# A change to a kernel

A Trainium2 kernel in raw Bass. Each change is traced through the code before it is run; then its result is given, and at the end why.

## The inputs

From the reference program:

~~~python
kernel_name = 'mk_conv_preact_d1_conv_nchw128_r2_c775bd'
_drawn_inputs = setup_inputs
def setup_inputs(seed: int=0):
    np.random.seed(seed)
    _w = jnp.asarray
    def _rec_inputs():
        import jax
        import jax.numpy as jnp
        _gk = jax.random.key(seed)
        x = -0.0002091 + 1 * jax.random.normal(jax.random.fold_in(_gk, 1), (32, 64, 56, 56), jnp.float32)
        return x
    x = _rec_inputs()
    def _L0_conv_setup():
        import jax, jax.numpy as jnp
        import numpy as np
        from jax import lax
        BN_EPS = 1e-05
        W_BITS = 8
        def quantize_weight(w, bits):
            qmax = 2.0 ** (bits - 1) - 1.0
            scale = jnp.max(jnp.abs(w)) / qmax
            wq = jnp.round(w / scale) * scale
            return w + lax.stop_gradient(wq - w)
        def conv3x3(x, w, b):
            y = lax.conv_general_dilated(x, w, window_strides=(1, 1), padding=((1, 1), (1, 1)), dimension_numbers=('NCHW', 'OIHW', 'NCHW'))
            return y + b[None, :, None, None]
        def batchnorm(x, gamma, beta):
            mu = jnp.mean(x, axis=(0, 2, 3), keepdims=True)
            var = jnp.var(x, axis=(0, 2, 3), keepdims=True)
            xhat = (x - mu) * lax.rsqrt(var + BN_EPS)
            return gamma[None, :, None, None] * xhat + beta[None, :, None, None]
        key = jax.random.key(seed)
        ks = jax.random.split(key, 5)
        N, C, H, W = (32, 64, 56, 56)
        x = jax.random.normal(ks[0], (N, C, H, W), dtype=jnp.float32)
        w1 = jax.random.normal(ks[1], (C, C, 3, 3), dtype=jnp.float32) * 0.05
        b1 = jax.random.normal(ks[2], (C,), dtype=jnp.float32) * 0.01
        w2 = jax.random.normal(ks[3], (C, C, 3, 3), dtype=jnp.float32) * 0.05
        b2 = jax.random.normal(ks[4], (C,), dtype=jnp.float32) * 0.01
        return {'x': x, 'w1': w1, 'b1': b1, 'gamma1': jnp.ones((C,), jnp.float32), 'beta1': jnp.zeros((C,), jnp.float32), 'w2': w2, 'b2': b2, 'gamma2': jnp.ones((C,), jnp.float32), 'beta2': jnp.zeros((C,), jnp.float32)}
    _L0_conv_all = _L0_conv_setup()
    _L0_conv_in = {k: v for k, v in _L0_conv_all.items() if k in ('w1', 'b1', 'gamma1', 'beta1', 'w2', 'b2', 'gamma2', 'beta2')}
    del _L0_conv_all
    return {'x': x, 'L0_conv_w1': _L0_conv_in['w1'], 'L0_conv_b1': _L0_conv_in['b1'], 'L0_conv_gamma1': _L0_conv_in['gamma1'], 'L0_conv_beta1': _L0_conv_in['beta1'], 'L0_conv_w2': _L0_conv_in['w2'], 'L0_conv_b2': _L0_conv_in['b2'], 'L0_conv_gamma2': _L0_conv_in['gamma2'], 'L0_conv_beta2': _L0_conv_in['beta2']}
def setup_inputs(seed=0):
    import zlib
    import numpy as np
    out = dict(_drawn_inputs(seed))
    spreads = {'L0_conv_gamma1': (1.0, 0.2),
     'L0_conv_beta1': (0.0, 0.1),
     'L0_conv_gamma2': (1.0, 0.2),
     'L0_conv_beta2': (0.0, 0.1)}
    factors = {}
    for name, (base, spread) in spreads.items():
        noise = np.random.default_rng([zlib.crc32(name.encode()), seed]).standard_normal(out[name].shape)
        drawn = base * np.exp(spread * noise) if base else spread * noise
        out[name] = jnp.asarray(drawn.astype(out[name].dtype))
    for name, factor in factors.items():
        out[name] = (out[name] * factor).astype(out[name].dtype)
    return out
~~~

## The kernel

This version passes the check below. Parts that the changes do not touch are left out, as marked.

~~~python
from contextlib import ExitStack
import concourse.bass as bass
from concourse import mybir
F32 = mybir.dt.float32
F16 = mybir.dt.float16
BF16 = mybir.dt.bfloat16
U32 = mybir.dt.uint32
ALU = mybir.AluOpType
ACT = mybir.ActivationFunctionType
AX = mybir.AxisListType
P = 128
GN_EPS = 1e-5
BN_EPS = 1e-5
QMAX = 127.0
ROUND = 12582912.0
GN_SCALE = 512.0
GN_GAIN = GN_SCALE * 2.0 ** 0.5
BN_SCALE = 64.0
def conv_block_kernel(nc, x, w1, b1, g1, be1, w2, b2, g2, be2, out):
    NIMG, C, H, W = x.shape
    assert C == 64 and H == 56 and W == 56 and NIMG == 32
    NP = NIMG // 2
    PIX = H * W
    J = H // 2
    KB = J + 1
    AREA = 2 * KB * W
    RB = 7
    CH = RB * W
    NQ = J // RB
    NT = C * 9
    RES = 13
    SPILL = NP - RES
    LEAD = 2
    NJ = 2
    NPC = 4
    BUF = (0, 1, 2, 1)
    GN_CHUNK = 8 * W
    NGN = PIX // GN_CHUNK
    PAIR2 = [*range(SPILL, NP), *range(SPILL)]
    SLOT2 = [t + SPILL if t < RES - SPILL else t - (RES - SPILL) for t in range(NP)]
    PAIR3 = [*range(2 * SPILL, NP), *range(2 * SPILL)]
    SLOT3 = [*range(2 * SPILL, RES), *range(2 * SPILL), *range(2 * SPILL, 3 * SPILL)]
    ACT_MADE = [(t, j) for t in range(3) for j in range(1, 4)]
    SUMMED = {(t, q) for t in range(4, 13) for q in (0, 2, 3)} | {(13, 0), (13, 2), (14, 0), (14, 2),
                                                                 (15, 0), (15, 1), (15, 2)}
    BN_PLAN = {4: [(0, 0)], 5: [(0, 1), (4, 1)], 6: [(0, 2), (0, 3), (5, 1)], 7: [(1, 0), (6, 1)],
               8: [(1, 1), (1, 2), (7, 1)], 9: [(1, 3), (2, 0), (8, 1)], 10: [(2, 1), (2, 2), (9, 1)],
               11: [(2, 3), (10, 1)], 12: [(3, 0), (11, 1)], 13: [(3, 1), (12, 1)],
               14: [(3, 2), (3, 3), (13, 1), (13, 3)], 15: [(14, 1), (14, 3), (15, 3)]}
    BN_ORDER = [[r for t in sorted(BN_PLAN) for r in BN_PLAN[t]], [(t, q) for t in range(NP) for q in range(NQ)]]
    BN_GROUPS = ((16, 29, 30), (16, 32, 48, 63, 64))
    assert sorted([*SUMMED, *BN_ORDER[0]]) == BN_ORDER[1]
    SPILL_AT = (6, 8, 10)
    with ExitStack() as ctx:
        def sb(name, shape, dt):
            return ctx.enter_context(nc.sbuf_tensor(name, shape, dt))
        def psum(name, shape, dt):
            return ctx.enter_context(nc.psum_tensor(name, shape, dt))
        def sem(name):
            return ctx.enter_context(nc.semaphore(name))
        y1_spill = nc.dram_tensor("y1_spill", [SPILL, P, AREA], F32, kind="Internal").ap()
        y2_spill = nc.dram_tensor("y2_spill", [SPILL, P, PIX], F32, kind="Internal").ap()
# ... lines 63 to 65 left out
        used = 0
        def part(n):
            nonlocal used
            used += n
            assert used <= AREA
            return xa[:, used - n:used]
        wraw = [part(NT)[0:C], part(NT)[0:C]]
        wq = [part(NT // 2).bitcast(BF16)[0:C].rearrange("o (t i) -> o t i", t=9) for _ in range(2)]
        identf = part(C)[0:C]
        identb = part(C // 2).bitcast(BF16)[0:C]
        wabsb = part(P)[0:C]
        par_rows = part(P)[0:32]
        ones = part(P)
        idx = part(32)
        idxt = part(32)
        eye = part(32)
        neg_half = part(1)
        pos_round = part(1)[0:C]
        ysums = part(2 * len(SUMMED)).rearrange("p (k n) -> p k n", k=2)
        ytotal = part(2)
        squares = part(CH).bitcast(BF16).rearrange("p (s m) -> p s m", s=2)
        neg_round = part(1)[0:C]
        wmat = [sb(f"wmat{n}", [P, 9, C], BF16) for n in (1, 2)]
        bn_avg = sb("bn_avg", [P, P], F32)
        par = sb("par", [P, 6], F32)
        wabs = sb("wabs", [P, 2], F32)
        wstat = sb("wstat", [P, 4], F32)
        qscale = sb("qscale", [P, 2], F32)
        evac_scale = sb("evac_scale", [P, 2], F32)
        pow2 = sb("pow2", [P, 2], F32)
        pabs = sb("pabs", [P, 2], F32)
# ... lines 97 to 113 left out
        conv_ps = psum("conv_ps", [P, 3, 2, 512], F32)
        stat_ps = psum("stat_ps", [P, 512], F32)
        wt_ps = psum("wt_ps", [P, 2 * 512], BF16)
# ... lines 117 to 123 left out
        params_spread = sem("params_spread")
        params_ready = sem("params_ready")
# ... lines 126 to 132 left out
        wmat_ready = sem("wmat_ready")
# ... lines 134 to 146 left out
        direct_act = [sem(f"direct_act{n}") for n in (1, 2)]
        hi_ready = [sem(f"hi_ready{n}") for n in (1, 2)]
        lo_ready = [sem(f"lo_ready{n}") for n in (1, 2)]
        round_done = [sem(f"round_done{n}") for n in (1, 2)]
        evacuated = [sem(f"evacuated{n}") for n in (1, 2)]
        bn_seen = [sem(f"bn_seen{n}") for n in (1, 2)]
        half_taken = [sem(f"half_taken{n}") for n in (1, 2)]
        half_seen = [sem(f"half_seen{n}") for n in (1, 2)]
        bn_step = [sem(f"bn_step{n}") for n in (1, 2)]
        bn_sums = [sem(f"bn_sums{n}") for n in (1, 2)]
        bn_combined = [sem(f"bn_combined{n}") for n in (1, 2)]
        bn_chain = [sem(f"bn_chain{n}") for n in (1, 2)]
        bn_var_ready = [sem(f"bn_var_ready{n}") for n in (1, 2)]
        bn_sd_ready = [sem(f"bn_sd_ready{n}") for n in (1, 2)]
        bn_coef_ready = [sem(f"bn_coef_ready{n}") for n in (1, 2)]
        halo_done = sem("halo_done")
        y1_spilled = [sem(f"y1_spilled{n}") for n in range(SPILL)]
        y1_loaded = [sem(f"y1_loaded{n}") for n in range(SPILL)]
        y2_spilled = [sem(f"y2_spilled{n}") for n in range(SPILL)]
        y2_loaded = [sem(f"y2_loaded{n}") for n in range(SPILL)]
        skip_coef = sem("skip_coef")
        x3_loaded = [sem(f"x3_loaded{b}") for b in range(3)]
        u_ready = sem("u_ready")
        sum_ready = sem("sum_ready")
        out_ready = sem("out_ready")
        first_stored = [sem(f"first_stored{n}") for n in range(SPILL)]
        out_stored = sem("out_stored")
        A1, B1, A2 = bn_w[:, 0, 8:9], bn_w[:, 0, 9:10], bn_w[:, 1, 8:9]
        def pair_view(t, i):
            return t[2 * i:2 * i + 2].rearrange("n c h w -> (n c) (h w)")
        def piece(ap, ph, j):
            flat = lambda a: a.rearrange("p s r w -> p s (r w)")
            if ph == 0:
                v = ap[:, 0:2 * (J - 1) * W].rearrange("p (s r w) -> p s r w", s=2, w=W)
                first, stop = ((0, 9), (9, 16), (16, 23), (23, J - 1))[j]
                return [flat(v[:, :, first:stop])] + ([ap[:, 2 * (J - 1) * W:PIX]] if j == 3 else [])
            v = ap.rearrange("p (s r w) -> p s r w", s=2, w=W)
            first, stop = ((0, 10), (10, 17), (17, 24), (24, KB))[j]
            return [flat(v[:, :, first:stop])]
        def whole(ap, ph):
            return ap[:, 0:PIX] if ph == 0 else ap
        def slot_of(ph, t):
            return slots[:, (t % RES) if ph == 0 else SLOT2[t]]
        def hi_of(t):
            return split[:, t % 2, 0]
        def lo_of(t):
            return split[:, t % 2, 1]
        def round_rows(slot, ph, q):
            if ph == 0:
                v = slot.rearrange("p (s m) -> p s m", s=2)[:, :, W:]
            else:
                v = slot[:, 0:PIX].rearrange("p (s m) -> p s m", s=2)
            return v[:, :, q * CH:(q + 1) * CH]
        x3_buffers = [xa[:, 0:PIX]] + [
            split[:, k].rearrange("p h a -> p (h a)").bitcast(F32)[:, 0:PIX] for k in range(2)]
        spread_ps = stat_ps[:, 0:C]
        params_ps = wt_ps[:, NT:NT + 12].bitcast(F32)
        combined_ps = stat_ps[:, C + 8:C + 10]
        block = ctx.enter_context(nc.Block())
        @block.sync
        def _(sp):
            rows = 16 * W
            for n in range(4):
                stop = min(PIX, (n + 1) * rows)
                sp.dma_start(slots[:, 0, n * rows:stop], pair_view(x, 0)[:, n * rows:stop]).then_inc(x0_loaded[n], 16)
            for t in range(1, RES - 1):
                sp.dma_start(slots[:, t, 0:PIX], pair_view(x, t)).then_inc(x_loaded[t], 16)
            sp.wait_ge(lo_ready[0], NQ + 1)
            sp.dma_start(slots[:, RES - 1, 0:PIX], pair_view(x, RES - 1)).then_inc(x_loaded[RES - 1], 16)
            for t in range(NP):
                s = t % RES
                v = slots[:, s].rearrange("p (s r w) -> p s r w", s=2, w=W)
                sp.wait_ge(evacuated[0], NQ * (t + 1))
                if t >= 1:
                    sp.wait_ge(halo_done, 32 * t)
                sp.dma_start(v[C:P, :, 0, :], v[0:C, :, J, :]).then_inc(halo_done, 16)
                sp.dma_start(v[0:C, :, 0, :], v[C:P, :, 1, :]).then_inc(halo_done, 16)
                if t in SPILL_AT:
                    n = SPILL_AT.index(t)
                    sp.wait_ge(bn_seen[0], BN_ORDER[0].index((n, NQ - 1)) + 1)
                    sp.dma_start(y1_spill[n], slots[:, n]).then_inc(y1_spilled[n], 16)
                if t - 1 in SPILL_AT:
                    n = SPILL_AT.index(t - 1)
                    sp.wait_ge(y1_spilled[n], 16)
                    sp.dma_start(slots[:, n, 0:PIX], pair_view(x, RES + n)).then_inc(x_loaded[RES + n], 16)
            for t in range(SPILL):
                sp.wait_ge(evacuated[1], NQ * (t + 1))
                sp.dma_start(y2_spill[t], slots[:, SLOT2[t], 0:PIX]).then_inc(y2_spilled[t], 16)
                if t == 0:
                    sp.wait_ge(lo_ready[1], NQ)
                    sp.dma_start(x3_buffers[0], pair_view(x, PAIR3[0])).then_inc(x3_loaded[0], 16)
                sp.wait_ge(bn_seen[1], NQ * (t + 1))
                sp.wait_ge(y2_spilled[t], 16)
                sp.dma_start(slots[:, SLOT2[NP - SPILL + t]], y1_spill[t]).then_inc(y1_loaded[t], 16)
            sp.wait_ge(round_done[1], NQ * (NP - 1))
            sp.dma_start(x3_buffers[1], pair_view(x, PAIR3[1])).then_inc(x3_loaded[1], 16)
            sp.wait_ge(round_done[1], NQ * NP)
            sp.dma_start(x3_buffers[2], pair_view(x, PAIR3[2])).then_inc(x3_loaded[2], 16)
            for u in range(NP):
                dst, src = pair_view(out, PAIR3[u]), slots[:, SLOT3[u], 0:PIX]
                stored = first_stored[u] if u < SPILL else out_stored
                for k in range(4):
                    if u > 0 and k < 3:
                        continue
                    cols = slice(k * PIX // 4, (k + 1) * PIX // 4) if u == 0 else slice(0, PIX)
                    sp.wait_ge(out_ready, 4 * u + k + 1)
                    sp.dma_start(dst[:, cols], src[:, cols]).then_inc(stored, 16)
                if u + 3 < NP:
                    sp.dma_start(x3_buffers[u % 3], pair_view(x, PAIR3[u + 3])).then_inc(x3_loaded[u % 3], 16)
                if SPILL <= u < 2 * SPILL:
                    n = u - SPILL
                    sp.wait_ge(first_stored[n], 64 if n == 0 else 16)
                    sp.dma_start(slots[:, SLOT3[NP - SPILL + n], 0:PIX], y2_spill[n]).then_inc(y2_loaded[n], 16)
            sp.wait_ge(out_stored, 16 * (NP - SPILL))
        @block.gpsimd
        def _(pool):
            def evacuation_scale(n):
                pool.wait_ge(qscale_ready, n + 1)
                nc.gpsimd.tensor_scalar(evac_scale[:, n:n + 1], qscale[:, n:n + 1],
                                        1.0 / (GN_SCALE, BN_SCALE)[n], None, ALU.mult).then_inc(evac_scale_ready, 1)
                pool.wait_ge(evac_scale_ready, n + 1)
# ... lines 268 to 285 left out
            STEPS = 7
# ... lines 287 to 310 left out
        def _(sc):
            sc.dma_start(wraw[0], w1.rearrange("o i a b -> o (i a b)")).then_inc(weights_loaded[0], 16)
            for r, v in enumerate((b1, g1, be1, b2, g2, be2)):
                sc.dma_start(par_rows[r:r + 1].rearrange("r (h c) -> r h c", h=2),
                             v.rearrange("(r c) -> r c", r=1).unsqueeze(1).to_broadcast([1, 2, C])).then_inc(params_loaded, 16)
            sc.dma_start(wraw[1], w2.rearrange("o i a b -> o (i a b)")).then_inc(weights_loaded[1], 16)
            def affine(ph, t):
                if ph == 0:
                    return ACT.Identity, gn_b_all[:, t:t + 1], gn_s_all[:, t:t + 1]
                return ACT.Relu, B1, A1
            def wait_source(ph, t):
                if ph == 0:
                    sc.wait_ge(gn_coef_ready, t + 1)
                elif t >= NP - SPILL:
                    sc.wait_ge(y1_loaded[t - (NP - SPILL)], 16)
                else:
                    sc.wait_ge(halo_done, 32 * (PAIR2[t] + 1))
            def hi_whole(ph, t):
                func, bias, scale = affine(ph, t)
                wait_source(ph, t)
                nc.scalar.activation(whole(hi_of(t), ph), whole(slot_of(ph, t), ph), func, bias=bias,
                                     scale=scale).then_inc(hi_ready[ph], NQ)
            def hi_piece(ph, t, j):
                func, bias, scale = affine(ph, t)
                if j == 0:
                    wait_source(ph, t)
                for h, a in zip(piece(hi_of(t), ph, j), piece(slot_of(ph, t), ph, j)):
                    ins = nc.scalar.activation(h, a, func, bias=bias, scale=scale)
                ins.then_inc(hi_ready[ph], 1)
            def hi_and_act(t, j):
                hi_piece(0, t, j)
                func, bias, scale = affine(0, t)
                for a in piece(slot_of(0, t), 0, j):
                    ins = nc.scalar.activation(a, a, func, bias=bias, scale=scale)
                ins.then_inc(act_ready, 1)
            summed = 0
            summed_rounds = [NQ * t + q for t, q in sorted(SUMMED)]
            def evacuate(ph, t, q):
                nonlocal summed
                sc.wait_ge(round_done[ph], NQ * t + q + 1)
                if ph == 0 and t < NPC:
                    sc.wait_ge(lo_ready[0], NQ * t + min(q + 2, NQ))
                if ph == 1 and q == 0 and t < 2:
                    if t == 0:
                        sc.wait_ge(hi_ready[1], NQ)
                        sc.wait_ge(direct_act[1], NQ)
                    else:
                        sc.wait_ge(lo_ready[1], 2 * NQ)
                dst = round_rows(slot_of(ph, t), ph, q)
                src, bias, scale = conv_ps[:, BUF[q], :, 0:CH], par[:, 3 * ph:3 * ph + 1], evac_scale[:, ph:ph + 1]
                total = None
                if ph == 0 and (t, q) in SUMMED:
                    if summed:
                        sc.wait_ge(evacuated[0], summed_rounds[summed - 1] + 1)
                    nc.scalar.activation(squares, src, ACT.Square, bias=bias, scale=scale,
                                         accum_out=ysums[:, 1, summed:summed + 1])
                    total = ysums[:, 0, summed:summed + 1]
                    summed += 1
                if (t, q) == (NP - 1, NQ - 1):
                    nc.scalar.activation(dst[:, 1], src[:, 1], ACT.Identity, bias=bias, scale=scale).then_inc(half_taken[ph], 1)
                    sc.wait_ge(half_seen[ph], 1)
                    dst, src = dst[:, 0], src[:, 0]
                nc.scalar.activation(dst, src, ACT.Identity, bias=bias, scale=scale, accum_out=total).then_inc(evacuated[ph], 1)
            def weight_round(n):
                sc.wait_ge(inverse_ready, n + 1)
                nc.scalar.activation(wraw[n], wraw[n], ACT.Identity, bias=pos_round,
                                     scale=wstat[0:C, n + 2:n + 3]).then_inc(rounded, 1)
            def weight_quantise(n):
                sc.wait_ge(rounded, n + 1)
                nc.scalar.activation(wq[n], wraw[n].rearrange("o (i t) -> o t i", t=9), ACT.Identity,
                                     bias=neg_round).then_inc(quantised, 1)
            def gn_sqrt(t):
                sc.wait_ge(gn_var_ready, t + 1)
                nc.scalar.activation(gn_sd[:, :], gn_tmp[:, t % 2, 2:3], ACT.Sqrt).then_inc(gn_sd_ready, 1)
            sc.wait_ge(consts_set, 7)
            nc.scalar.activation(warm[:, :], ones[:, 0:1], ACT.Sqrt)
            sc.wait_ge(params_spread, 1)
            nc.scalar.copy(par[:, :], params_ps).then_inc(params_ready, 1)
            weight_round(0)
            gn_sqrt(0)
            weight_quantise(0)
            hi_piece(0, 0, 0)
            sc.wait_ge(params_ready, 1)
            sc.wait_ge(evac_scale_ready, 1)
            hi_and_act(0, 1)
            hi_and_act(0, 2)
            evacuate(0, 0, 0)
            hi_and_act(0, 3)
            evacuate(0, 0, 1)
            evacuate(0, 0, 2)
            gn_sqrt(1)
            hi_piece(0, 1, 0)
            evacuate(0, 0, 3)
            hi_and_act(1, 1)
            evacuate(0, 1, 0)
            hi_and_act(1, 2)
            evacuate(0, 1, 1)
            hi_and_act(1, 3)
            evacuate(0, 1, 2)
            hi_piece(0, 2, 0)
            evacuate(0, 1, 3)
            hi_and_act(2, 1)
            hi_and_act(2, 2)
            evacuate(0, 2, 0)
# ... lines 415 to 422 left out
            evacuate(0, 3, 0)
            hi_whole(0, 4)
            evacuate(0, 3, 1)
            evacuate(0, 3, 2)
            for t in range(4, NP):
                evacuate(0, t - 1, 3)
                if t + 1 < NP:
                    hi_whole(0, t + 1)
                evacuate(0, t, 0)
                evacuate(0, t, 1)
                if t == NP - 3:
                    weight_round(1)
                evacuate(0, t, 2)
                if t == NP - 3:
                    weight_quantise(1)
            evacuate(0, NP - 1, 3)
            def bn_sqrt(ph):
                sc.wait_ge(bn_var_ready[ph], 1)
                nc.scalar.activation(bn_sd[:, ph:ph + 1], bn_w[:, ph, 3:4], ACT.Sqrt, scale=-1.0).then_inc(bn_sd_ready[ph], 1)
            bn_sqrt(0)
            sc.wait_ge(bn_coef_ready[0], 1)
            sc.wait_ge(evac_scale_ready, 2)
            for j in range(4):
                hi_piece(1, 0, j)
# ... lines 447 to 460 left out
            bn_sqrt(1)
            sc.wait_ge(skip_coef, 3)
            for u in range(NP):
                s = slots[:, SLOT3[u]]
                if u >= NP - SPILL:
                    sc.wait_ge(y2_loaded[u - (NP - SPILL)], 16)
                i = PAIR3[u]
                if u == 0:
                    for k in range(4):
                        cols = s[:, k * PIX // 4:(k + 1) * PIX // 4]
                        nc.scalar.activation(cols, cols, ACT.Identity, bias=skip_b[:, i:i + 1],
                                             scale=A2).then_inc(u_ready, 1)
                else:
                    nc.scalar.activation(s[:, 0:PIX], s[:, 0:PIX], ACT.Identity, bias=skip_b[:, i:i + 1],
                                         scale=A2).then_inc(u_ready, 4)
        @block.vector
        def _(dve):
            def chain(semaphore):
                n = 0
                def step(ins):
                    nonlocal n
                    n += 1
                    ins.then_inc(semaphore, 1)
                    dve.wait_ge(semaphore, n)
                return step
# ... lines 486 to 498 left out
            def weight_absmax(n):
                dve.wait_ge(weights_loaded[n], 16)
                setup_step(nc.vector.tensor_reduce(wabs[0:C, n:n + 1], wraw[n], AX.X, ALU.max, apply_absolute_value=True))
                dve.wait_ge(consts_set, 7)
                nc.vector.tensor_scalar(wabsb, ones[0:C, :], wabs[0:C, n:n + 1], None, ALU.mult).then_inc(absmax_ready, 1)
            def weight_scale(n):
                dve.wait_ge(absmax_spread, n + 1)
                setup_step(nc.vector.tensor_reduce(wstat[:, n:n + 1], spread_ps, AX.X, ALU.max))
                nc.vector.tensor_scalar(qscale[:, n:n + 1], wstat[:, n:n + 1], 1.0 / QMAX, None, ALU.mult).then_inc(qscale_ready, 1)
                dve.wait_ge(qscale_ready, n + 1)
                nc.vector.reciprocal(wstat[:, n + 2:n + 3], qscale[:, n:n + 1]).then_inc(inverse_ready, 1)
            def power_of_two():
                dve.wait_ge(params_ready, 1)
                setup_step(nc.vector.tensor_reduce(pabs[:, 0:1], par[:, 1:3], AX.X, ALU.add, apply_absolute_value=True))
                setup_step(nc.vector.tensor_scalar(pabs[:, 1:2].bitcast(U32), pabs[:, 0:1].bitcast(U32), 0x7F800000, None,
                                                   ALU.bitwise_and))
                setup_step(nc.vector.tensor_scalar(pow2[:, 0:1], pabs[:, 1:2], 2.0 ** -60, None, ALU.max))
                setup_step(nc.vector.reciprocal(pabs[:, 0:1], pow2[:, 0:1]))
                setup_step(nc.vector.tensor_scalar(pow2[:, 1:2], pabs[:, 0:1], BN_SCALE, None, ALU.mult))
                setup_step(nc.vector.tensor_scalar(bn_affine[:, 0, 0:1], par[:, 1:2], 0.5, pow2[:, 1:2], ALU.mult, ALU.mult))
                setup_step(nc.vector.tensor_scalar(bn_affine[:, 0, 1:2], par[:, 2:3], pow2[:, 1:2], None, ALU.mult))
                setup_step(nc.vector.tensor_scalar(bn_affine[:, 1, 0:1], par[:, 4:5], 0.5, None, ALU.mult))
                setup_step(nc.vector.tensor_copy(bn_affine[:, 1, 1:2], par[:, 5:6]))
            def conv1_matrix():
                dve.wait_ge(transposed, 1)
                nc.vector.tensor_copy(wmat[0][:, :, :].rearrange("p t o -> p (t o)"), wt_ps[:, 0:NT]).then_inc(wmat_ready, 1)
            def conv2_matrix():
                dve.wait_ge(transposed, 2)
                nc.vector.tensor_scalar(wmat[1][:, :, :].rearrange("p t o -> p (t o)"), wt_ps[:, 0:NT], pow2[:, 0:1], None,
                                        ALU.mult).then_inc(wmat_ready, 1)
            def gn_stats(t, first=0, stop=NGN):
                m = t % 2
                if first == 0:
                    if t >= 1:
                        dve.wait_ge(x_loaded[t], 16)
                    if t >= 2:
                        dve.wait_ge(gn_aggregated, t - 1)
                for n in range(first, stop):
                    if t == 0 and n % 2 == 0:
                        dve.wait_ge(x0_loaded[n // 2], 16)
                    ins = nc.vector.bn_stats(gn_tup[:, m, n, :], slots[:, t % RES, n * GN_CHUNK:(n + 1) * GN_CHUNK])
                if stop == NGN:
                    ins.then_inc(gn_tuples, 1)
            def gn_aggregate(t):
                m = t % 2
                dve.wait_ge(gn_tuples, t + 1)
                if t >= 2:
                    dve.wait_ge(gn_coef_ready, t - 1)
                nc.vector.bn_aggr(gn_mv[:, m, :], gn_tup[:, m].rearrange("p a b -> p (a b)")).then_inc(gn_aggregated, 1)
                dve.wait_ge(gn_aggregated, t + 1)
                nc.vector.stream_shuffle(gn_swap[:, m, :], gn_mv[:, m, :], [n ^ 1 for n in range(32)]).then_inc(gn_swapped, 1)
            def gn_variance(t):
                m = t % 2
                tmp = lambda c: gn_tmp[:, m, c:c + 1]
                dve.wait_ge(gn_swapped, t + 1)
                nc.vector.tensor_tensor(gn_sum[:, m, :], gn_mv[:, m, :], gn_swap[:, m, :], ALU.add)
                gn_step(nc.vector.tensor_tensor(tmp(0), gn_mv[:, m, 0:1], gn_swap[:, m, 0:1], ALU.subtract))
                gn_step(nc.vector.tensor_scalar(tmp(1), tmp(0), tmp(0), 0.5, ALU.mult, ALU.mult))
                nc.vector.tensor_scalar(tmp(2), gn_sum[:, m, 1:2], tmp(1), 2 * GN_EPS, ALU.add, ALU.add).then_inc(gn_var_ready, 1)
# ... lines 558 to 568 left out
            def apart(ph, t, j):
                return (t < 2 and j == 0) if ph == 0 else t == 0
            def area_of(ph, t, j):
                if apart(ph, t, j):
                    return slots[:, RES - 1] if ph == 0 else xa
                return slot_of(ph, t)
            def act(ph, t, j=None):
                scale, bias = (gn_s_all[:, t:t + 1], gn_b_all[:, t:t + 1]) if ph == 0 else (A1, B1)
                views = lambda ap: [whole(ap, ph)] if j is None else piece(ap, ph, j)
                if not apart(ph, t, j):
                    dve.wait_ge(hi_ready[ph], NQ * t + (NQ if j is None else j + 1))
                elif ph == 0:
                    dve.wait_ge(gn_coef_ready, t + 1)
                for a, s in zip(views(area_of(ph, t, j)), views(slot_of(ph, t))):
                    ins = nc.vector.tensor_scalar(a, s, scale, bias, ALU.mult, ALU.add)
                ins.then_inc(direct_act[ph], 1)
                acted[ph] += 1
            def lo(ph, t, j=None):
                views = lambda ap: [whole(ap, ph)] if j is None else piece(ap, ph, j)
                dve.wait_ge(hi_ready[ph], NQ * t + (NQ if j is None else j + 1))
                if ph == 0 and (t, j) in ACT_MADE:
                    dve.wait_ge(act_ready, ACT_MADE.index((t, j)) + 1)
                else:
                    dve.wait_ge(direct_act[ph], acted[ph])
                for a, h, l in zip(views(area_of(ph, t, j)), views(hi_of(t)), views(lo_of(t))):
                    if ph == 0:
                        ins = nc.vector.tensor_tensor(l, a, h, ALU.subtract)
                    else:
                        ins = nc.vector.scalar_tensor_tensor(out=l, in0=a, scalar=0.0, in1=h, op0=ALU.max, op1=ALU.subtract)
                ins.then_inc(lo_ready[ph], NQ if j is None else 1)
            def act_and_lo(ph, t, j=None):
                act(ph, t, j)
                lo(ph, t, j)
            bn_steps = [chain(s) for s in bn_step]
            taken = [0, 0]
            def bn_stats(ph, *rounds):
                for t, q in rounds:
                    n = taken[ph]
                    assert BN_ORDER[ph][n] == (t, q)
                    g = sum(n >= stop for stop in BN_GROUPS[ph])
                    first = BN_GROUPS[ph][g - 1] if g else 0
                    if n == first and g:
                        dve.wait_ge(bn_sums[ph], g)
                    last = (t, q) == (NP - 1, NQ - 1)
                    if last:
                        dve.wait_ge(round_done[ph], NQ * NP)
                        dve.wait_ge(evac_scale_ready, ph + 1)
                        rows = conv_ps[:, BUF[q], :, 0:CH]
                    else:
                        dve.wait_ge(evacuated[ph], NQ * t + q + 1)
                        rows = round_rows(slot_of(ph, t), ph, q)
                    for s in range(2):
                        if last and s == 1:
                            ins.then_inc(half_seen[ph], 1)
                            dve.wait_ge(half_taken[ph], 1)
                        ins = nc.vector.bn_stats(bn_tup[:, 2 * (n - first) + s, :], rows[:, s, :])
                    ins.then_inc(bn_seen[ph], 1)
                    taken[ph] += 1
                    if n + 1 == BN_GROUPS[ph][g]:
                        bn_accumulate(ph, first, n + 1, last)
            def bn_accumulate(ph, first, stop, raw):
                step = bn_steps[ph]
                mean, second = bn_mv[:, 0:1], bn_mv[:, 1:2]
                dve.wait_ge(bn_seen[ph], stop)
                step(nc.vector.bn_aggr(bn_mv[:, :], bn_tup[:, 0:2 * (stop - first), :].rearrange("p a b -> p (a b)")))
                if raw:
                    scale = evac_scale[:, ph:ph + 1]
                    nc.vector.tensor_scalar(mean, mean, scale, par[:, 3 * ph:3 * ph + 1], ALU.mult, ALU.add)
                    step(nc.vector.tensor_scalar(second, second, scale, scale, ALU.mult, ALU.mult))
                step(nc.vector.scalar_tensor_tensor(out=second, in0=mean, scalar=mean, in1=second, op0=ALU.mult, op1=ALU.add))
                nc.vector.scalar_tensor_tensor(out=bn_acc[ph][:, :], in0=bn_mv[:, :], scalar=float(stop - first) / NQ,
                                               in1=bn_acc[ph][:, :], op0=ALU.mult, op1=ALU.add).then_inc(bn_sums[ph], 1)
                dve.wait_ge(bn_sums[ph], BN_GROUPS[ph].index(stop) + 1)
            def bn_add_summed():
                step = bn_steps[0]
                dve.wait_ge(evacuated[0], NQ * NP - 1)
                step(nc.vector.tensor_reduce(ytotal, ysums, AX.X, ALU.add))
                step(nc.vector.scalar_tensor_tensor(out=bn_acc[0][:, :], in0=ytotal, scalar=1.0 / PIX, in1=bn_acc[0][:, :],
                                                    op0=ALU.mult, op1=ALU.add))
            def bn_coefficients(ph):
                step = chain(bn_chain[ph])
                v = lambda c: bn_w[:, ph, c:c + 1]
                mean, neg_mean, neg_var, root = v(0), v(4), v(3), v(5)
                half_gamma, beta = bn_affine[:, ph, 0:1], bn_affine[:, ph, 1:2]
                dve.wait_ge(bn_combined[ph], 1)
                step(nc.vector.tensor_copy(bn_w[:, ph, 0:2], combined_ps))
                step(nc.vector.scalar_tensor_tensor(out=v(2), in0=mean, scalar=mean, in1=v(1), op0=ALU.mult, op1=ALU.subtract))
                nc.vector.tensor_scalar(neg_var, v(2), 0.0, BN_EPS, ALU.min, ALU.subtract).then_inc(bn_var_ready[ph], 1)
                step(nc.vector.tensor_scalar(neg_mean, mean, -1.0, None, ALU.mult))
                dve.wait_ge(bn_sd_ready[ph], 1)
                step(nc.vector.reciprocal(root, bn_sd[:, ph:ph + 1]))
                nc.vector.tensor_tensor(v(7), root, half_gamma, ALU.mult)
                step(nc.vector.scalar_tensor_tensor(out=v(6), in0=root, scalar=root, in1=neg_var, op0=ALU.mult, op1=ALU.mult))
                step(nc.vector.scalar_tensor_tensor(out=v(8), in0=v(6), scalar=3.0, in1=v(7), op0=ALU.add, op1=ALU.mult))
                shift = nc.vector.scalar_tensor_tensor(out=v(9), in0=v(8), scalar=neg_mean, in1=beta, op0=ALU.mult, op1=ALU.add)
                if ph == 0:
                    shift.then_inc(bn_coef_ready[0], 1)
                else:
                    step(shift)
                    nc.vector.tensor_scalar(skip_b[:, :], gn_b_all[:, :], v(9), None, ALU.add).then_inc(skip_coef, 1)
            def skip_coefficients():
                nc.vector.tensor_scalar(skip_s[:, :], gn_s_all[:, :], 1.0 / GN_SCALE, None, ALU.mult).then_inc(skip_coef, 1)
                nc.vector.tensor_scalar(gn_b_all[:, :], gn_b_all[:, :], 1.0 / GN_SCALE, None, ALU.mult).then_inc(skip_coef, 1)
                dve.wait_ge(skip_coef, 2)
# ... lines 673 to 715 left out
            gn_stats(5, 0, 2)
            act_and_lo(0, 3, 1)
            act_and_lo(0, 3, 2)
            gn_stats(5, 2, 5)
            act_and_lo(0, 3, 3)
            gn_stats(5, 5, NGN)
            gn_aggregate(5)
            act_and_lo(0, 4)
            for t in range(4, NP):
                if t + LEAD < NP:
                    gn_stats(t + LEAD)
                    gn_aggregate(t + LEAD)
                if t + 1 < NP:
                    act_and_lo(0, t + 1)
                if t == NP - 5:
                    weight_absmax(1)
                if t == NP - 3:
                    weight_scale(1)
                if t == NP - 2:
                    power_of_two()
                if t == NP - 1:
                    conv2_matrix()
                    bn_stats(0, *BN_PLAN[t][:-1])
                    bn_add_summed()
                    bn_stats(0, BN_PLAN[t][-1])
                else:
                    bn_stats(0, *BN_PLAN[t])
            bn_coefficients(0)
            dve.wait_ge(bn_coef_ready[0], 1)
            act(1, 0, 0)
            act(1, 0, 1)
            lo(1, 0, 0)
            act(1, 0, 2)
# ... lines 749 to 751 left out
            lo(1, 0, 3)
            act_and_lo(1, 1, 0)
            bn_stats(1, (0, 0))
            act_and_lo(1, 1, 1)
# ... lines 756 to 768 left out
            for u in range(NP):
                s, xs = slots[:, SLOT3[u]], x3_buffers[u % 3]
                dve.wait_ge(x3_loaded[u % 3], 16 * (u // 3 + 1))
                for k in range(4):
                    if u > 0 and k < 3:
# ... lines 774 to 783 left out
        def _(pe):
            def keep_warm(n, count):
                for _ in range(count):
                    nc.tensor.matmul(conv_ps[:, 0, 0, 0:CH], wmat[n][:, 0:2, :].rearrange("p t o -> p (t o)"),
                                     wmat[n][:, :, :].rearrange("p t o -> p (t o)")[:, 0:CH], start=True, stop=True)
            def spread_absmax(n):
                pe.wait_ge(absmax_ready, n + 1)
                nc.tensor.transpose(spread_ps, wabsb, identf).then_inc(absmax_spread, 1)
            def weight_transposes(n):
                pe.wait_ge(quantised, n + 1)
                for tap in range(9):
                    for h in range(2):
                        mm = nc.tensor.transpose(wt_ps[C * h:C * h + C, tap * C:tap * C + C], wq[n][:, tap, :], identb)
                mm.then_inc(transposed, 1)
            TAPS = ((1, 1), (1, 0), (1, 2), (0, 1), (0, 0), (0, 2), (2, 1), (2, 0), (2, 2))
            def one_tile(ph, n, part, k, q, a, b, last):
                ky, kx = TAPS[n]
                src = part[C * a:C * a + C, k]
# ... lines 802 to 810 left out
                else:
                    rows = src.rearrange("p (s r w) -> p s r w", s=2, w=W)[:, b]
                    top = RB * q + ky
                    if half == 0 and q == NQ - 1 and ky == 2:
                        nc.tensor.matmul(bank[:, RB - 1, w0:w1], lhs, rows[:, 0, w0 + kx - 1:w1 + kx - 1], start=False, stop=False)
                        r1 = RB - 1
                return nc.tensor.matmul(bank[:, r0:r1, w0:w1], lhs, rows[:, top + r0:top + r1, w0 + kx - 1:w1 + kx - 1],
                                        start=n == 0 and part is hi_all, stop=last)
            hi_all, lo_all = split[:, :, 0], split[:, :, 1]
            def conv(ph, t, pieced=False, after=None):
                for q in range(NQ):
                    if q == 3:
                        pe.wait_ge(evacuated[ph], t * NQ + 2)
                    elif t >= 1:
                        pe.wait_ge(evacuated[ph], t * NQ + (-3, 0, -1)[q])
                    for part, ready in ((hi_all, hi_ready), (lo_all, lo_ready)):
                        if pieced:
                            pe.wait_ge(ready[ph], NQ * t + q + 1)
                        elif q == 0:
                            pe.wait_ge(ready[ph], t * NQ + NQ)
                        for n in range(9):
                            for a in range(2):
                                for b in range(2):
                                    mm = one_tile(ph, n, part, t % 2, q, a, b, n == 8 and part is lo_all)
                    mm.then_inc(round_done[ph], 1)
                    if after and q in after:
                        after[q]()
            pe.wait_ge(ident_made, 1)
            pe.wait_ge(consts_set, 7)
            pe.wait_ge(params_loaded, 6 * 16)
            nc.tensor.transpose(params_ps, par_rows[0:6], identf[0:6, 0:6]).then_inc(params_spread, 1)
            spread_absmax(0)
            keep_warm(1, 8)
            weight_transposes(0)
            keep_warm(1, 2)
            pe.wait_ge(wmat_ready, 1)
            for t in range(NPC):
                conv(0, t, True)
            for t in range(NPC, NP - 4):
                conv(0, t)
            conv(0, NP - 4, False, {0: lambda: spread_absmax(1)})
            conv(0, NP - 3)
            conv(0, NP - 2, False, {0: lambda: weight_transposes(1)})
            conv(0, NP - 1)
            def bn_combine(ph):
                pe.wait_ge(averages_made, 8)
                pe.wait_ge(bn_sums[ph], len(BN_GROUPS[ph]))
                nc.tensor.matmul(combined_ps, bn_avg[:, :], bn_acc[ph][:, :], start=True, stop=True).then_inc(bn_combined[ph], 1)
            pe.wait_ge(evacuated[0], NQ * NP - 3)
            pe.wait_ge(wmat_ready, 2)
            keep_warm(1, 16)
            bn_combine(0)
            keep_warm(1, 18)
            pe.wait_ge(evacuated[0], NQ * NP)
            conv(1, 0, True)
            conv(1, 1, True)
            for t in range(2, NP):
                conv(1, t)
            bn_combine(1)
_INS = ['x', 'L0_conv_w1', 'L0_conv_b1', 'L0_conv_gamma1', 'L0_conv_beta1',
        'L0_conv_w2', 'L0_conv_b2', 'L0_conv_gamma2', 'L0_conv_beta2']
def kernel(**inputs):
# ... lines 873 to 878 left out
    for name in _INS:
        a = _np.ascontiguousarray(inputs[name])
        arrays[f"in_{name}_dram"] = a
        args.append(nc.dram_tensor(f"in_{name}_dram", a.shape, _mybir.dt.from_np(a.dtype), kind="ExternalInput").ap())
    shape = inputs["x"].shape
    args.append(nc.dram_tensor("out_0_dram", shape, _mybir.dt.float32, kind="ExternalOutput").ap())
# ... lines 885 to 888 left out
~~~

## The check

Each version is built for the chip and then run in the instruction-level simulator with its race detector on. The run must end, and the outputs must be finite and agree with the reference within bounds. A version can fail by a data race, a semaphore race, a deadlock, NaN or inf, wrong values, a read of memory that it has not written, or a refusal by the build. The simulator fills memory that was never written with NaN and refuses most reads of bytes that still belong to an earlier tile. The race detector takes semaphore waits and drains, with what follows from them, as order. Queue order serves between TensorE's matmuls and transposes, except in the row-tile case below; on another engine it does not order a compute instruction's write after an earlier compute instruction's read, whatever the distance. It also counts as data races, when nothing orders them, two engines on one PSUM bank and 32-partition quadrant, reads included; two matmuls from different row tiles of one tiling mode into one bank and quadrant; and two Pool instructions in which different Q7 cores both read or both write the same 16 partitions, the cores being counted from each operand's start partition. A wait on an engine's compute instruction covers its earlier compute instructions. Most reads of SBUF or PSUM bytes last written under another tensor's name are refused, padding included.

## Change 1, to the kernel above

~~~diff
--- before.py
+++ after.py
@@ -41,14 +41,12 @@
     PAIR3 = [*range(2 * SPILL, NP), *range(2 * SPILL)]
     SLOT3 = [*range(2 * SPILL, RES), *range(2 * SPILL), *range(2 * SPILL, 3 * SPILL)]
     ACT_MADE = [(t, j) for t in range(3) for j in range(1, 4)]
-    SUMMED = {(t, q) for t in range(4, 13) for q in (0, 2, 3)} | {(13, 0), (13, 2), (14, 0), (14, 2),
-                                                                 (15, 0), (15, 1), (15, 2)}
-    BN_PLAN = {4: [(0, 0)], 5: [(0, 1), (4, 1)], 6: [(0, 2), (0, 3), (5, 1)], 7: [(1, 0), (6, 1)],
-               8: [(1, 1), (1, 2), (7, 1)], 9: [(1, 3), (2, 0), (8, 1)], 10: [(2, 1), (2, 2), (9, 1)],
-               11: [(2, 3), (10, 1)], 12: [(3, 0), (11, 1)], 13: [(3, 1), (12, 1)],
-               14: [(3, 2), (3, 3), (13, 1), (13, 3)], 15: [(14, 1), (14, 3), (15, 3)]}
+    SUMMED = [(t, q) for t in range(4, 13) for q in (1, 0, 2, 3)] + [(13, 0), (13, 2), (14, 0), (14, 2), (15, 0)]
+    BN_PLAN = {4: [(0, 0)], 5: [(0, 1), (0, 2)], 6: [(0, 3), (1, 0)], 7: [(1, 1), (1, 2)], 8: [(1, 3), (2, 0)],
+               9: [(2, 1), (2, 2)], 10: [(2, 3), (3, 0)], 11: [(3, 1), (3, 2)], 12: [(3, 3)],
+               14: [(13, 1), (13, 3), (14, 1)], 15: [(14, 3), (15, 1), (15, 2), (15, 3)]}
     BN_ORDER = [[r for t in sorted(BN_PLAN) for r in BN_PLAN[t]], [(t, q) for t in range(NP) for q in range(NQ)]]
-    BN_GROUPS = ((16, 29, 30), (16, 32, 48, 63, 64))
+    BN_GROUPS = ((16, 22, 23), (16, 32, 48, 63, 64))
     assert sorted([*SUMMED, *BN_ORDER[0]]) == BN_ORDER[1]
     SPILL_AT = (6, 8, 10)
     with ExitStack() as ctx:
@@ -83,7 +81,7 @@
         pos_round = part(1)[0:C]
         ysums = part(2 * len(SUMMED)).rearrange("p (k n) -> p k n", k=2)
         ytotal = part(2)
-        squares = part(CH).bitcast(BF16).rearrange("p (s m) -> p s m", s=2)
+        squares = [part(CH).bitcast(BF16).rearrange("p (s m) -> p s m", s=2) for _ in range(2)]
         neg_round = part(1)[0:C]
         wmat = [sb(f"wmat{n}", [P, 9, C], BF16) for n in (1, 2)]
         bn_avg = sb("bn_avg", [P, P], F32)
@@ -150,6 +148,7 @@
         round_done = [sem(f"round_done{n}") for n in (1, 2)]
         evacuated = [sem(f"evacuated{n}") for n in (1, 2)]
         bn_seen = [sem(f"bn_seen{n}") for n in (1, 2)]
+        squared = sem("squared")
         half_taken = [sem(f"half_taken{n}") for n in (1, 2)]
         half_seen = [sem(f"half_seen{n}") for n in (1, 2)]
         bn_step = [sem(f"bn_step{n}") for n in (1, 2)]
@@ -178,7 +177,7 @@
             flat = lambda a: a.rearrange("p s r w -> p s (r w)")
             if ph == 0:
                 v = ap[:, 0:2 * (J - 1) * W].rearrange("p (s r w) -> p s r w", s=2, w=W)
-                first, stop = ((0, 9), (9, 16), (16, 23), (23, J - 1))[j]
+                first, stop = ((0, 10), (10, 17), (17, 24), (24, J - 1))[j]
                 return [flat(v[:, :, first:stop])] + ([ap[:, 2 * (J - 1) * W:PIX]] if j == 3 else [])
             v = ap.rearrange("p (s r w) -> p s r w", s=2, w=W)
             first, stop = ((0, 10), (10, 17), (17, 24), (24, KB))[j]
@@ -200,7 +199,7 @@
         x3_buffers = [xa[:, 0:PIX]] + [
             split[:, k].rearrange("p h a -> p (h a)").bitcast(F32)[:, 0:PIX] for k in range(2)]
         spread_ps = stat_ps[:, 0:C]
-        params_ps = wt_ps[:, NT:NT + 12].bitcast(F32)
+        params_ps = stat_ps[:, C:C + 6]
         combined_ps = stat_ps[:, C + 8:C + 10]
         block = ctx.enter_context(nc.Block())
         @block.sync
@@ -232,12 +231,14 @@
             for t in range(SPILL):
                 sp.wait_ge(evacuated[1], NQ * (t + 1))
                 sp.dma_start(y2_spill[t], slots[:, SLOT2[t], 0:PIX]).then_inc(y2_spilled[t], 16)
-                if t == 0:
-                    sp.wait_ge(lo_ready[1], NQ)
-                    sp.dma_start(x3_buffers[0], pair_view(x, PAIR3[0])).then_inc(x3_loaded[0], 16)
+            for t in range(SPILL):
+                sp.wait_ge(evacuated[1], NQ * (t + SPILL + 1))
                 sp.wait_ge(bn_seen[1], NQ * (t + 1))
                 sp.wait_ge(y2_spilled[t], 16)
                 sp.dma_start(slots[:, SLOT2[NP - SPILL + t]], y1_spill[t]).then_inc(y1_loaded[t], 16)
+            sp.wait_ge(evacuated[1], NQ * (2 * SPILL + 1))
+            sp.wait_ge(lo_ready[1], NQ)
+            sp.dma_start(x3_buffers[0], pair_view(x, PAIR3[0])).then_inc(x3_loaded[0], 16)
             sp.wait_ge(round_done[1], NQ * (NP - 1))
             sp.dma_start(x3_buffers[1], pair_view(x, PAIR3[1])).then_inc(x3_loaded[1], 16)
             sp.wait_ge(round_done[1], NQ * NP)
@@ -343,13 +344,8 @@
                 for a in piece(slot_of(0, t), 0, j):
                     ins = nc.scalar.activation(a, a, func, bias=bias, scale=scale)
                 ins.then_inc(act_ready, 1)
-            summed = 0
-            summed_rounds = [NQ * t + q for t, q in sorted(SUMMED)]
             def evacuate(ph, t, q):
-                nonlocal summed
                 sc.wait_ge(round_done[ph], NQ * t + q + 1)
-                if ph == 0 and t < NPC:
-                    sc.wait_ge(lo_ready[0], NQ * t + min(q + 2, NQ))
                 if ph == 1 and q == 0 and t < 2:
                     if t == 0:
                         sc.wait_ge(hi_ready[1], NQ)
@@ -360,17 +356,20 @@
                 src, bias, scale = conv_ps[:, BUF[q], :, 0:CH], par[:, 3 * ph:3 * ph + 1], evac_scale[:, ph:ph + 1]
                 total = None
                 if ph == 0 and (t, q) in SUMMED:
-                    if summed:
-                        sc.wait_ge(evacuated[0], summed_rounds[summed - 1] + 1)
-                    nc.scalar.activation(squares, src, ACT.Square, bias=bias, scale=scale,
-                                         accum_out=ysums[:, 1, summed:summed + 1])
-                    total = ysums[:, 0, summed:summed + 1]
-                    summed += 1
+                    n = SUMMED.index((t, q))
+                    total = ysums[:, 0, n:n + 1]
                 if (t, q) == (NP - 1, NQ - 1):
                     nc.scalar.activation(dst[:, 1], src[:, 1], ACT.Identity, bias=bias, scale=scale).then_inc(half_taken[ph], 1)
                     sc.wait_ge(half_seen[ph], 1)
                     dst, src = dst[:, 0], src[:, 0]
                 nc.scalar.activation(dst, src, ACT.Identity, bias=bias, scale=scale, accum_out=total).then_inc(evacuated[ph], 1)
+            def sum_squares(t, q):
+                if (t, q) in SUMMED:
+                    n = SUMMED.index((t, q))
+                    if n >= 2:
+                        sc.wait_ge(squared, n - 1)
+                    nc.scalar.activation(squares[n % 2], conv_ps[:, BUF[q], :, 0:CH], ACT.Square, bias=par[:, 0:1],
+                                         scale=evac_scale[:, 0:1], accum_out=ysums[:, 1, n:n + 1]).then_inc(squared, 1)
             def weight_round(n):
                 sc.wait_ge(inverse_ready, n + 1)
                 nc.scalar.activation(wraw[n], wraw[n], ACT.Identity, bias=pos_round,
@@ -384,21 +383,21 @@
                 nc.scalar.activation(gn_sd[:, :], gn_tmp[:, t % 2, 2:3], ACT.Sqrt).then_inc(gn_sd_ready, 1)
             sc.wait_ge(consts_set, 7)
             nc.scalar.activation(warm[:, :], ones[:, 0:1], ACT.Sqrt)
-            sc.wait_ge(params_spread, 1)
-            nc.scalar.copy(par[:, :], params_ps).then_inc(params_ready, 1)
             weight_round(0)
             gn_sqrt(0)
             weight_quantise(0)
             hi_piece(0, 0, 0)
+            sc.wait_ge(params_spread, 1)
+            nc.scalar.copy(par[:, :], params_ps).then_inc(params_ready, 1)
+            hi_and_act(0, 1)
+            hi_and_act(0, 2)
             sc.wait_ge(params_ready, 1)
             sc.wait_ge(evac_scale_ready, 1)
-            hi_and_act(0, 1)
-            hi_and_act(0, 2)
             evacuate(0, 0, 0)
             hi_and_act(0, 3)
             evacuate(0, 0, 1)
+            gn_sqrt(1)
             evacuate(0, 0, 2)
-            gn_sqrt(1)
             hi_piece(0, 1, 0)
             evacuate(0, 0, 3)
             hi_and_act(1, 1)
@@ -426,15 +425,18 @@
             evacuate(0, 3, 2)
             for t in range(4, NP):
                 evacuate(0, t - 1, 3)
+                sum_squares(t - 1, 3)
                 if t + 1 < NP:
                     hi_whole(0, t + 1)
                 evacuate(0, t, 0)
                 evacuate(0, t, 1)
+                sum_squares(t, 1)
+                sum_squares(t, 0)
                 if t == NP - 3:
                     weight_round(1)
+                    weight_quantise(1)
                 evacuate(0, t, 2)
-                if t == NP - 3:
-                    weight_quantise(1)
+                sum_squares(t, 2)
             evacuate(0, NP - 1, 3)
             def bn_sqrt(ph):
                 sc.wait_ge(bn_var_ready[ph], 1)
@@ -641,7 +643,8 @@
                 dve.wait_ge(bn_sums[ph], BN_GROUPS[ph].index(stop) + 1)
             def bn_add_summed():
                 step = bn_steps[0]
-                dve.wait_ge(evacuated[0], NQ * NP - 1)
+                dve.wait_ge(evacuated[0], NQ * (NP - 1) + 1)
+                dve.wait_ge(squared, len(SUMMED))
                 step(nc.vector.tensor_reduce(ytotal, ysums, AX.X, ALU.add))
                 step(nc.vector.scalar_tensor_tensor(out=bn_acc[0][:, :], in0=ytotal, scalar=1.0 / PIX, in1=bn_acc[0][:, :],
                                                     op0=ALU.mult, op1=ALU.add))
@@ -725,21 +728,20 @@
                 if t + LEAD < NP:
                     gn_stats(t + LEAD)
                     gn_aggregate(t + LEAD)
-                if t + 1 < NP:
-                    act_and_lo(0, t + 1)
-                if t == NP - 5:
+                if t == NP - 4:
                     weight_absmax(1)
                 if t == NP - 3:
                     weight_scale(1)
-                if t == NP - 2:
                     power_of_two()
                 if t == NP - 1:
                     conv2_matrix()
-                    bn_stats(0, *BN_PLAN[t][:-1])
+                    bn_stats(0, *BN_PLAN[t][:-2])
                     bn_add_summed()
-                    bn_stats(0, BN_PLAN[t][-1])
+                    bn_stats(0, *BN_PLAN[t][-2:])
                 else:
-                    bn_stats(0, *BN_PLAN[t])
+                    bn_stats(0, *BN_PLAN.get(t, ()))
+                if t + 1 < NP:
+                    act_and_lo(0, t + 1)
             bn_coefficients(0)
             dve.wait_ge(bn_coef_ready[0], 1)
             act(1, 0, 0)
@@ -823,6 +825,9 @@
                         pe.wait_ge(evacuated[ph], t * NQ + 2)
                     elif t >= 1:
                         pe.wait_ge(evacuated[ph], t * NQ + (-3, 0, -1)[q])
+                    earlier = (t, 1) if q == 3 else (t - 1, (0, 3, 2)[q])
+                    if ph == 0 and earlier in SUMMED:
+                        pe.wait_ge(squared, SUMMED.index(earlier) + 1)
                     for part, ready in ((hi_all, hi_ready), (lo_all, lo_ready)):
                         if pieced:
                             pe.wait_ge(ready[ph], NQ * t + q + 1)
@@ -837,20 +842,20 @@
                         after[q]()
             pe.wait_ge(ident_made, 1)
             pe.wait_ge(consts_set, 7)
+            spread_absmax(0)
+            keep_warm(1, 10)
+            weight_transposes(0)
+            keep_warm(1, 2)
             pe.wait_ge(params_loaded, 6 * 16)
             nc.tensor.transpose(params_ps, par_rows[0:6], identf[0:6, 0:6]).then_inc(params_spread, 1)
-            spread_absmax(0)
-            keep_warm(1, 8)
-            weight_transposes(0)
-            keep_warm(1, 2)
             pe.wait_ge(wmat_ready, 1)
             for t in range(NPC):
                 conv(0, t, True)
             for t in range(NPC, NP - 4):
                 conv(0, t)
-            conv(0, NP - 4, False, {0: lambda: spread_absmax(1)})
+            conv(0, NP - 4, False, {2: lambda: spread_absmax(1)})
             conv(0, NP - 3)
-            conv(0, NP - 2, False, {0: lambda: weight_transposes(1)})
+            conv(0, NP - 2, False, {2: lambda: weight_transposes(1)})
             conv(0, NP - 1)
             def bn_combine(ph):
                 pe.wait_ge(averages_made, 8)
~~~

### Trace

1. Hunks in order.
- `SUMMED` becomes a list of 36+5 = 41 rounds; `BN_PLAN` and `BN_GROUPS[0]` change.
- `squares` becomes two buffers in `xa`; new semaphore `squared`.
- Phase-0 `piece` boundaries become 10/17/24.
- `params_ps` moves from `wt_ps` to `stat_ps[:, C:C+6]`.
- Sync: y1 reloads and the first x3 load are delayed.
- `evacuate` loses its `lo_ready` wait and its Square; `sum_squares` is added and reads `conv_ps`.
- ACT startup and loop are reordered; `bn_add_summed` waits change.
- DVE loop: `bn_stats` now precedes `act_and_lo`; weight work moves.
- PE: `squared` waits in `conv`, startup reordered, hooks moved to q=2.

2. Plan counts. The BN_PLAN running totals are 1, 3, 5, 7, 9, 11, 13, 15, 16, then 19 at t=14 and 23 at t=15. With 41 this makes 64, so the assertion holds. Group 22 ends after (15,2) and group 23 is the raw (15,3), so `last` falls alone in its group.

3. Space in `xa`: 1152 + 576 + 64 + 32 + 128 + 128 + 128 + 96 + 1 + 1 = 2306 words. Adding ysums 82, ytotal 2, squares 784 and neg_round 1 gives 3175, against AREA = 2·29·56 = 3248. It fits. Each `part(392)` as BF16 is 784 elements, exactly 2×392.

4. Does the removed `lo_ready` wait expose in-place overwrites for t<4? Evacuation q writes slot rows 1+7q..7+7q and 30+7q..36+7q. Piece 0 now covers rows 0..9 and 27..36; pieces 1 and 2 end at rows 43 and 50; piece 3 takes the rest. Round 0 writes 1..7 and 30..36, all in piece 0; round 1 writes up to 43; round 2 up to 50; round 3 writes 22..28 and 51..57. Every overwritten input row therefore lies in pieces 0..q. PE waits `ready[ph]` at `NQ * t + q + 1` for hi and lo before the round, and ACT waits `round_done`. The wider pieces replace the old wait soundly.

5. Does the params transpose collide with the DVE read of `spread_ps` in the same bank? The transpose now follows `weight_transposes(0)`, which waits `quantised`. That follows `rounded`, `inverse_ready` and the DVE reduce. ACT's copy waits `params_spread`. The later `spread_absmax(1)` comes after PE waits on evacuations that ACT issues after `params_ready`. Ordered. `par` is first used as a bias after that wait.

6. Squares order. At t=4 ACT issues (4,1), (4,0), (4,2), and at t=5 it issues (4,3), matching list indices 0..3. The tail is (13,0), (13,2), (14,0), (14,2), (15,0), total 41. Buffer reuse waits `squared >= n-1`, which covers square n-2.

7. PSUM reuse within `conv`. For t=5, q=0 rewrites pair 0 after square (4,0), value 2; q=1 waits (4,3), value 4; q=2 waits (4,2), value 3; q=3 waits (5,1), value 5. All later writes of a pair inside phase 0 wait for its square. At t=15, q=0 waits (14,0) and q=2 waits (14,2), value 40. For q=1 and q=3 the predecessors (14,3) and (15,1) are not summed.

8. Who protects the last square, (15,0), value 41? ACT issues `evacuate(0,15,0)` giving `evacuated[0]` 61, then `evacuate(0,15,1)` giving 62, and only then `sum_squares(15,0)`, which reads `conv_ps[:, 0, :, 0:CH]`. After `conv(0, NP - 1)` PE executes `pe.wait_ge(evacuated[0], NQ * NP - 3)`, which is 61, and `pe.wait_ge(wmat_ready, 2)`, then `keep_warm(1, 16)`, which writes `conv_ps[:, 0, 0, 0:CH]`. That is the same bank, partitions and columns.

9. Can another wait order them? Conv(15) q=3 waits `evacuated` 62, whose instruction precedes the square on ACT, so it does not cover it. `wmat_ready` 2 comes from `conv2_matrix`, which DVE issues before `bn_stats` at t=15 and before `bn_add_summed` waits for `squared` 41. `hi_ready`, `lo_ready` and `quantised` values used by PE come from earlier work. `bn_combine(0)` waits `bn_sums`, which does follow the square, but it is after the 16 warm-up matmuls. `pe.wait_ge(evacuated[0], NQ * NP)` is later still. Nothing orders the read before the write. Previously Square preceded the evacuation that gave 61, so the wait sufficed. The Trainium skill's PSUM page requires engines to be kept apart by bank and quadrant, and names a TensorE write against a ScalarE read as a collision.

10. Do DVE and ACT deadlock before that point? At iteration 12 DVE issues `weight_absmax(1)` before its `bn_stats`; PE needs it after round (12,2), and lo(12) was made in iteration 11. `weight_scale(1)` at 13 waits the spread from conv 12, which does not need lo(13)'s successor. ACT's `weight_round(1)` at 13 then proceeds, and the transposes come after (14,2). At 14, bn_stats(14,1) needs `evacuated` 58, reachable with lo(14) from iteration 13. No cycle.

11. Spills: (0,3), (1,3), (2,3) are seen in iterations 6, 8, 10, matching `SPILL_AT`. The y1 reloads wait for at most 24 evacuations in phase 2, and are first used at `t` = 13. `x3_buffers[0]` still waits `lo_ready[1]` 4. DVE reuse of `xa` at act(1,0) follows `squared` 41, so the two squares buffers are safe there.

12. The build counts, space and the earlier phases hold. The first fault is the end of phase 0: PE's warm-up writes of bank 0 are unordered against ACT's Square of (15,0). In time the square may well finish during round (15,3), and the warm-up data is discarded, so values may stay right. A detector that takes waits as order should still report it. The forecast is a data race.

Verdict before the run: it fails with a data race (chance of passing: 5 in 100).

### Result

The version failed with a data race.

~~~text
PsumBankConflict: PSUM bank conflict (core 0): PE WRITE(conv_ps) and the earlier Activation READ(conv_ps) both use PSUM bank 0, partitions 0-31, and nothing orders them: the earlier instruction is Activation instruction #163 and engine PE is only synchronized with Activation instructions through #162.
Prior Instruction I-790 : ACT Activation wait:S[squared]>=39 out=[dt.bfloat16@xa_set+4780:[[6496, 128], [1, 784]], dt.float32@xa_set+2387:[[3248, 128], [1, 1]]] in=[dt.float32@conv_ps_set:[[3072, 128], [512, 2], [1, 392]], dt.float32@par_set:[[6, 128], [1, 1]], dt.float32@evac_scale_set:[[2, 128], [1, 1]], 0] func=ActivationFunctionType.Square  update:S[squared]++1
Current Instruction I-6858 :  PE Matmult wait:S[wmat_ready]>=2 out=[dt.float32@conv_ps_set:[[3072, 128], [1, 392]]] in=[dt.bfloat16@wmat2_set:[[576, 128], [1, 392]], dt.bfloat16@wmat2_set:[[576, 128], [1, 128]]] start_tensor_calc=True stop_tensor_calc=True tile_size=(128, 128) tile_position=(0, 0) 
~~~

## Trying a fix

Steps 8 and 9 found this. Activation #163 is the Square of (15,0), list index 40, hence its own wait `squared` >= 39; PE covers Activation only through #162. `keep_warm(1, 16)` needs a wait for `squared` 41 before it.

~~~diff
--- before.py
+++ after.py
@@ -863,4 +863,5 @@
                 nc.tensor.matmul(combined_ps, bn_avg[:, :], bn_acc[ph][:, :], start=True, stop=True).then_inc(bn_combined[ph], 1)
             pe.wait_ge(evacuated[0], NQ * NP - 3)
+            pe.wait_ge(squared, len(SUMMED))
             pe.wait_ge(wmat_ready, 2)
             keep_warm(1, 16)
~~~

The 41st increment of `squared` comes from the Square of (15,0) itself, so the added wait orders its read of bank 0 before the warm-up writes. It cannot deadlock: that Square needs only `squared` 39 and rounds that PE has already issued. Inside phase 0 each summed round is covered by the wait in `conv`. The raw round (15,3) lies in other banks. What remains is a second fault, in the moved phase-1 loads or in left-out lines. Chance of passing: 89 in 100.

The patched version passed the check.

The run confirms that waiting for `squared` 41 before the warm-up clears the report and deadlocks nothing; it was not run on a chip. The patch cures the fault. It gives up only a start of the warm-up ahead of that Square, which bank 0 forbids. "Inside phase 0 each summed round is covered by the wait in `conv`" is false for (15,0): no phase-0 `conv` waits for 41.

## Why change 1 failed

The deciding rule, from the check, is that a wait on an engine's compute instruction covers that instruction and its earlier compute instructions, never a later one. Before the change the Square stood ahead of the evacuation in `evacuate`, so `evacuated[0]` 61 covered both reads of bank 0. By the Trainium skill's PSUM page an overlap on the chip is a collision error with wrong reader data, so the square sum could be corrupted. Round (15,3), 72 calls of `one_tile`, runs in between, so an actual overlap is unlikely.

The trace in hindsight. The forecast was right, by the right cause. Steps 8 and 9 decided it, and both hold. The message also agrees with step 3's layout: output word 2387 is 2306 + 41 + 40, and the BF16 offset 4780 is word 2390, where `squares` begins. The patched version's pass settles, for the check, the removed `lo_ready` wait, the moved `params_ps`, the later y1 reloads and the DVE reordering. The trace named no second fault, and none showed. No deciding step rested on left-out lines; step 12's timing remark is an estimate that no run shows.

To carry over. When a PSUM read moves behind the evacuation whose semaphore guarded it, list every later access of that bank by another engine, warm-up matmuls included. Check that each comes after a wait for the moved read's own semaphore or for something that follows it.
